# A change to a kernel

A Trainium2 kernel in raw Bass. Each change is traced through the code before it is run; then its result is given, and at the end why.

## The inputs

From the reference program:

~~~python
kernel_name = 'mk_seq_preln_d2_jaxref_r8_5a2305'
~~~

The reference program's inputs, by name, type and shape:

~~~text
L0_attn_x: float32 [8, 256, 128]
L0_attn_Wq: float32 [128, 128]
L0_attn_Wk: float32 [128, 128]
L0_attn_Wv: float32 [128, 128]
L0_attn_Wo: float32 [128, 128]
L0_attn_gate_w: float32 [8]
L0_ffn_W1: float32 [128, 512]
L0_ffn_b1: float32 [512]
L0_ffn_W2: float32 [512, 128]
L0_ffn_b2: float32 [128]
L1_attn_ln_g: float32 [128]
L1_attn_ln_b: float32 [128]
L1_attn_Wq: float32 [128, 128]
L1_attn_bq: float32 [128]
L1_attn_Wk: float32 [128, 128]
L1_attn_bk: float32 [128]
L1_attn_Wv: float32 [128, 128]
L1_attn_bv: float32 [128]
L1_ffn_w_gate: int32 [384, 128]
L1_ffn_w_up: int32 [384, 128]
L1_ffn_w_down: int32 [128, 384]
~~~

## The kernel

This version passes the check below. Parts that the changes do not touch are left out, as marked.

~~~python
from contextlib import ExitStack
import numpy as np
import concourse.bass as bass
from concourse import mybir
ALU = mybir.AluOpType
ACT = mybir.ActivationFunctionType
AX = mybir.AxisListType
F32 = mybir.dt.float32
F16 = mybir.dt.float16
BF16 = mybir.dt.bfloat16
I32 = mybir.dt.int32
U32 = mybir.dt.uint32
P = 128
B, S, D = 8, 256, 128
H, HD = 16, 8
TPB = S // P
INTER = 512
NI = INTER // P
HIDDEN = 384
NG = HIDDEN // P
HC = H // 2
LAM = 0.1
HADAMARD = 0.05
EPS = 1e-5
TWO_ONES = 0x3C003C00
SCALE = 1.0 / 127.0
QSCALE = 1.0 / float(np.sqrt(HD))
MROW = 96
RING = 8
ORDER = tuple((n // B, n % B) for n in range(2 * B))
NPH = len(ORDER)
PV = (6, 10, 14)
EARLY = 3
WARM = 20
STEP = ({"oT0": (1, 4), "norm_o": (1, 5), "zg": (1, 6), "z": (1, 7), "zT": (1, 9), "wo": (1, 10), "add_wo": (1, 11),
         "norm1": (1, 12), "xT1": (1, 15), "h0": (2, 1), "relu0": (2, 2), "relu1": (2, 4), "xb": (2, 4), "h1": (2, 5),
         "relu2": (2, 6), "relu3": (2, 7), "fa": (2, 7), "f": (2, 8), "add_f": (2, 9), "bn2": (2, 13), "norm2": (3, 2),
         "xT2": (3, 10), "copy_xT2": (3, 11), "q1": (3, 13), "qk1": (3, 13), "copy_q1": (3, 14), "copy_k1": (3, 14),
         "hi1": (4, 1), "lo1": (4, 10), "v1": (4, 0)},
        {"bv": (0, 10), "oT1": (1, 4), "norm_o": (1, 5), "res": (1, 6), "bn3": (1, 7), "norm3": (1, 8), "xT3": (1, 13), "hi3": (1, 13),
         "lo3": (1, 14), "gu0": (2, 2), "th0": (2, 2), "hidden0": (2, 3), "gu1": (2, 5), "th1": (2, 5), "hidden1": (2, 6),
         "gu2": (2, 9), "th2": (2, 9), "hidden2": (2, 10),
         "dn": (2, 13), "add_dn": (2, 14)})
STEP_OF = {(0, B - 1): {"xT2": (3, 7), "copy_xT2": (3, 8), "q1": (4, 7), "qk1": (4, 7), "copy_q1": (4, 8), "copy_k1": (4, 8),
                        "hi1": (4, 13), "lo1": (4, 14)},
           (1, B - 2): {"oT1": (1, 4), "norm_o": (1, 4), "res": None, "res_v": (1, 4), "bn3": (1, 5), "norm3": None,
                        "rstd3": (1, 5), "norm3_v": (1, 7), "xT3": (1, 12), "hi3": (1, 11), "lo3": (1, 11), "gu0": (1, 15),
                        "gu1": (1, 15), "gu2": (1, 15), "th0": (1, 13), "th1": (1, 14), "th2": (1, 15), "hidden0": (1, 15),
                        "hidden1": (1, 15), "hidden2": (1, 15), "dn": (2, 5), "add_dn": (2, 8)},
           (1, B - 1): {"oT1": (1, 4), "norm_o": (1, 4), "res": None, "res_v": (1, 5), "bn3": (1, 6), "norm3": None,
                        "rstd3": (1, 6), "norm3_v": (1, 7), "xT3": (1, 9), "hi3": (1, 9), "lo3": (1, 10), "gu0": (1, 11),
                        "gu1": (1, 11), "gu2": (1, 11), "th0": (1, 12), "th1": (1, 12), "th2": (1, 12), "hidden0": (1, 13),
                        "hidden1": (1, 13), "hidden2": (1, 13), "dn": (1, 14), "add_dn": (1, 15)}}
BANK = {"oT0": 6, "wo": 7, "xT1": 7, "h0": 7, "h1": 7, "f": 6, "xT2": 6, "qk1": 6,
        "oT1": 6, "xT3": 7, "gu0": 7, "gu1": 7, "gu2": 7, "dn": 6}
BANK_OF = {(1, B - 2): {"oT1": 6, "xT3": 2, "gu0": 7, "gu1": 2, "gu2": 6, "dn": 2},
           (1, B - 1): {"oT1": 7, "xT3": 3, "gu0": 0, "gu1": 1, "gu2": 4, "dn": 5}}
LAST_T = (3, 4, 0, 1)
STAGE_A = {3: dict(bn=None, norm=None, xT=-8, q=-6, k=-5, v=-3, rot_q=-4, rot_k=-3, sq_q=-4, sq_k=-2, hi=-1, lo=1),
           4: dict(bn=-2, norm=0, xT=3, q=5, k=6, v=7, rot_q=7, rot_k=8, sq_q=8, sq_k=10, hi=12, lo=14),
           5: dict(bn=6, norm=10, xT=13, q=15, k=17, v=18, rot_q=18, rot_k=20, sq_q=19, sq_k=21, hi=22, lo=24),
           6: dict(bn=18, norm=22, xT=27, q=28, k=29, v=30, rot_q=30, rot_k=32, sq_q=31, sq_k=33, hi=35, lo=37),
           7: dict(bn=34, norm=39, xT=43, q=44, k=45, v=46, rot_q=46, rot_k=52, sq_q=47, sq_k=53, hi=55, lo=57)}
A_BANK = {3: (6, 6, 7, 6), 4: (6, 6, 7, 6), 5: (6, 7, 6, 7), 6: (6, 6, 7, 6), 7: (6, 6, 7, 6)}
LOADS = {(L, b): (L * B + b - 2, "mid") for L in range(2) for b in range(B) if (L, b) > (0, 1)}
def phase(i):
    return ORDER[i] if 0 <= i < NPH else (None, None)
def when(L, b):
    return ORDER.index((L, b))
def slot_of(L, name, b):
    at = STEP_OF.get((L, b), {}).get(name, STEP[L].get(name)) if L is not None else None
    return None if at is None else H * (when(L, b) + at[0]) + at[1]
def due(L, name, i, s):
    return [b for b in range(B) if slot_of(L, name, b) == H * i + s]
def m1_slot(i):
    return 1 if phase(i - 4)[0] == 1 else 0
def m0_slot(i):
    return 10 if phase(i - 1)[0] == 1 else 9
def last_pv_slot(i):
    return 1 if phase(i - 1)[0] == 1 else 2
def bank_uses():
    uses = []
    for b in range(EARLY):
        p = b % 2
        uses += [(-100 + 4 * b + n, k, (name, b)) for n, (name, k) in
                 enumerate((("xT0", p), ("q", 2 + 3 * p), ("k", 3 + 3 * p), ("v0", 4 + 3 * p)))]
    for b, a in STAGE_A.items():
        uses += [(a[step], k, (name, b)) for name, step, k in zip(("xT0", "q", "k", "v0"), ("xT", "q", "k", "v"), A_BANK[b])]
    for i in range(NPH):
        uses += [(H * (i - 1) + m0_slot(i - 1), 6 if phase(i - 3)[0] == 1 else 7, ("mr0", i)), (H * i + m1_slot(i), 6, ("mr1", i))]
        L, b = ORDER[i]
        uses += [(slot_of(L, name, b), BANK_OF.get((L, b), BANK)[name], (name, b)) for name in BANK if name in STEP[L]]
    place, count, ahead = {}, [0] * 8, [0] * 8
    for at, k, name in sorted(uses):
        count[k] += 1
        place[name] = (k, count[k])
        if at < H:
            ahead[k] = count[k]
    return place, ahead
def head_of_slot(s):
    return 2 * (4 * (s // 8) + s % 4) + (s % 8) // 4
def program(nc, x, w0, tab, small, w1, wint, ident, masks, out):
    with ExitStack() as ctx:
        def sb(name, shape, dt=F32):
            return ctx.enter_context(nc.sbuf_tensor(name, shape, dt))
        def sem(name):
            return ctx.enter_context(nc.semaphore(name))
        scr = [nc.dram_tensor("scr0", [B, 2, 4, P, S], F16, kind="Internal").ap(),
               nc.dram_tensor("scr1", [B, 2, 2, P, S], F16, kind="Internal").ap()]
        NS = [4, 2]
        xs = sb("xs", [P, B * TPB, D])
        W0 = sb("W0", [P, 6 * D + INTER + NI * D])
        TAB = sb("TAB", [P, 2, 2 * S])
        SM = sb("SM", [P, 4 * D + NI + 5])
        W1 = sb("W1", [P, 3 * D])
        WI = sb("WI", [P, 3 * HIDDEN], I32)
        IDF = sb("IDF", [P, P])
        MSF = sb("MSF", [P, 2, P])
        JUNK = sb("JUNK", [P, 3, 3, P], BF16)
        WGU = sb("WGU", [P, 2 * HIDDEN], F16)
        WD = sb("WD", [P, NG, D])
# ... lines 122 to 127 left out
        EPSC = sb("EPSC", [P, 3, TPB])
        NMN = sb("NMN", [P, 4, 2, TPB])
        ZO = sb("ZO", [P, 3])
        STAT = sb("STAT", [P, 4, 2, TPB, 6])
        MV = sb("MV", [P, 4, 2, TPB, 2])
        VE = sb("VE", [P, 4, 2, TPB])
        RS = sb("RS", [P, 4, 2, TPB])
        HOLD = sb("HOLD", [P, 8])
        HELD = sb("HELD", [P, H])
        HELN = sb("HELN", [P, 4, 2])
        XN = [[sb(f"XN{n}{p}", [P, TPB, D]) for p in range(2)] for n in range(4)]
        XT = [[sb(f"XT{n}{p}", [P, S]) for p in range(2)] for n in range(3)]
        XHL = [sb(f"XHL{p}", [P, 2, S], F16) for p in range(2)]
        TQ = [sb(f"TQ{p}", [P, 2, 2 * S]) for p in range(2)]
        QR = [sb(f"QR{p}", [P, 2, 2, S]) for p in range(2)]
        PR = [sb(f"PR{p}", [P, 2, 4, S], F16) for p in range(2)]
        QR1 = [sb(f"QR1{p}", [P, 2, S]) for p in range(2)]
        PR1 = [sb(f"PR1{p}", [P, 2, 2, S], F16) for p in range(2)]
        VA = sb("VA", [P, B * TPB, D])
        VP = [sb(f"VP{p}", [P, TPB, H * 32]) for p in range(2)]
        QS = [sb(f"QS{p}", [P, H, S], F16) for p in range(2)]
        KS = [sb(f"KS{p}", [P, H, S], F16) for p in range(2)]
        PB = sb("PB", [P, RING, 2 * S])
        NM = [sb(f"NM{p}", [P, H, 2]) for p in range(2)]
        MT = [[sb(f"MT{p}{c}", [HC, S], F16) for c in range(2)] for p in range(2)]
        OT = [[sb(f"OT{p}{c}", [P, S]) for c in range(2)] for p in range(2)]
        REC = sb("REC", [P, 16, 2])
        Y = sb("Y", [P, TPB * D])
        ZG = sb("ZG", [P, TPB * D])
        Z = sb("Z", [P, TPB * D])
        ZT = sb("ZT", [P, S])
        HR = sb("HR", [P, NI, S])
        TH = [sb(f"TH{j}", [P, S]) for j in range(NG)]
        GA = [sb(f"GA{j}", [P, S]) for j in range(2)]
        HG = sb("HG", [P, NG, S])
        bank = [ctx.enter_context(nc.psum_tensor(f"bank{n}", [P, 512], F32)) for n in range(8)]
        SB_, TB_, VB_ = bank[0:3], bank[3:5], bank[5]
        place, used = bank_uses()
        s_x = [sem(f"x_loaded_{n}") for n in range(4)]
        s_id, s_wqk, s_wv, s_tab = sem("identity_loaded"), sem("w0_qk_loaded"), sem("w0_v_loaded"), sem("rope_tables_loaded")
        s_msf, s_sm, s_w0 = sem("masks_loaded"), sem("small_loaded"), sem("rest_of_w0_loaded")
# ... lines 169 to 183 left out
        s_rstd = [sem(f"rstd_{n}") for n in range(4)]
        s_xd = sem("normed_0_first")
        s_xn = [sem(f"normed_{n}") for n in range(4)]
# ... lines 187 to 193 left out
        s_mi = [sem(f"maxima_in_{c}") for c in range(2)]
# ... lines 195 to 204 left out
        def filled(name, b):
            k, n = place[name, b]
            return s_fill[k], n
        def emptied(name, b):
            k, n = place[name, b]
            return s_free[k], n
        def empties(name, b):
            return s_free[place[name, b][0]], 1
        def psum(name, b):
            return bank[place[name, b][0]]
        def xt_(b):
            return xs[:, b * TPB:(b + 1) * TPB, :]
        def va_(b):
            return VA[:, b * TPB:(b + 1) * TPB, :]
        def halves(t):
            return t[:, 0:S].rearrange("q (t d) -> q t d", t=TPB)
        def upper(t):
            return t[:, S:2 * S].rearrange("q (t d) -> q t d", t=TPB)
        def row(r):
            return r.rearrange("q (o d) -> q o d", o=1).to_broadcast([P, TPB, D])
        @block.sync
        def _(sp):
            x_tiles = x.rearrange("b (t p) d -> p (b t) d", p=P)
            def load_x(n, lo, hi):
                sp.dma_start(xs[:, lo * TPB:hi * TPB], x_tiles[:, lo * TPB:hi * TPB]).then_inc(s_x[n], 16)
            load_x(0, 0, 1)
            sp.dma_start(IDF[:, :], ident).then_inc(s_id, 16)
            sp.dma_start(W0[:, 0:4 * D], w0[:, 0:4 * D]).then_inc(s_wqk, 16)
            load_x(1, 1, 2)
            sp.dma_start(TAB[:, :, :], tab).then_inc(s_tab, 16)
            sp.dma_start(W0[:, 4 * D:5 * D], w0[:, 4 * D:5 * D]).then_inc(s_wv, 16)
            load_x(2, 2, 4)
            sp.dma_start(MSF[:, :, :], masks).then_inc(s_msf, 16)
            load_x(3, 4, 8)
            sp.dma_start(SM[:, :], small).then_inc(s_sm, 16)
            sp.dma_start(W0[:, 5 * D:], w0[:, 5 * D:]).then_inc(s_w0, 16)
            sp.dma_start(W1[:, :], w1).then_inc(s_w1, 16)
            sp.dma_start(WI[:, :], wint).then_inc(s_wi, 16)
            def load_stack(L, b, c):
                p, R = b % 2, NS[L] * HD
                h = R // 2
                cs = slice(HC * c, HC * (c + 1))
                if (L, b) < (0, 2):
                    sp.wait_ge(s_init[p], 2)
                    sp.wait_ge(s_ones[p], 1)
                else:
                    sp.wait_ge(s_t, H * (when(L, b) - 2) + HC * (c + 1))
                if L == 1 and b < 2:
                    n = (NS[0] - NS[1]) * HD * 3 // 2
                    sp.dma_start(KS[p][R + h:R + h + n, cs], QS[p][MROW + 1:MROW + 1 + n, cs]).then_inc(s_st[L][p][c], 16)
                sq, sk = [scr[L][b:b + 1, n].rearrange("o s (d h) t -> (o s d) h t", h=H) for n in range(2)]
                sp.wait_ge(s_scr[L][p][0], 16 * (b // 2 + 1))
                sp.dma_start(QS[p][0:R, cs], sq[:, cs]).then_inc(s_st[L][p][c], 16)
                sp.dma_start(QS[p][R:R + h, cs], sq[0:h, cs]).then_inc(s_st[L][p][c], 16)
                sp.wait_ge(s_scr[L][p][1], 16 * (b // 2 + 1))
                sp.dma_start(KS[p][0:h, cs], sk[0:h, cs]).then_inc(s_st[L][p][c], 16)
                sp.dma_start(KS[p][h:h + R, cs], sk[:, cs]).then_inc(s_st[L][p][c], 16)
            def store0(b):
                for n in range(2):
                    sp.wait_ge(s_lo, 2 * b + n + 1)
                    sp.dma_start(scr[0][b:b + 1, n].rearrange("o s f t -> f (o s) t"),
                                 PR[b % 2][:, n]).then_inc(s_scr[0][b % 2][n], 16)
            def store1(b):
                sp.wait_ge(s_lo1, b + 1)
                for n in range(2):
                    sp.dma_start(scr[1][b:b + 1, n].rearrange("o s f t -> f (o s) t"),
                                 PR1[b % 2][:, n]).then_inc(s_scr[1][b % 2][n], 16)
            def load_max(i, c):
                L, b = ORDER[i]
                sp.wait_ge(*emptied(f"mr{c}", i))
                sp.dma_start(QS[b % 2][MROW:MROW + 1, HC * c:HC * (c + 1), :], MT[i % 2][c][:, :]).then_inc(s_mi[c], 16)
            def store_out(b):
                sp.wait_ge(*emptied("dn", b))
                sp.dma_start(out[b:b + 1].rearrange("o (t p) d -> p (o t) d", p=P), xt_(b)).then_inc(s_out, 16)
            store0(0)
            for c in range(2):
                load_stack(0, 0, c)
# ... lines 282 to 286 left out
            for i in range(-1, NPH + 3):
# ... lines 288 to 309 left out
                for (L, b), (j, place_) in LOADS.items():
                    if j == i and place_ == "late":
                        load_stack(L, b, 0)
            sp.wait_ge(s_out, 16 * B)
        @block.gpsimd
        def _(pool):
            for n, v in enumerate((EPS, -0.5, -1.0)):
                pool.memset(EPSC[:, n], v).then_inc(s_eps, 1)
            pool.wait_ge(s_eps, 3)
            pool.memset(KS[0][MROW:P].bitcast(U32), TWO_ONES).then_inc(s_ones[0], 1)
            pool.wait_ge(s_ones[0], 1)
            def rstd(n, b):
                p, chain = b % 2, s_rstd[n]
                pool.wait_ge(s_var[n], b + 1)
                pool.tensor_tensor(VE[:, n, p], MV[:, n, p, :, 1], EPSC[:, 0], ALU.add).then_inc(chain, 1)
                pool.tensor_tensor(NMN[:, n, p], MV[:, n, p, :, 0], EPSC[:, 2], ALU.mult).then_inc(chain, 1)
                pool.wait_ge(chain, 3 * b + 2)
                pool.tensor_tensor(RS[:, n, p], VE[:, n, p], EPSC[:, 1], ALU.pow).then_inc(chain, 1)
            def norm(n, b):
                p = b % 2
                rstd(n, b)
                pool.wait_ge(s_rstd[n], 3 * b + 3)
                for t in range(TPB):
                    ins = pool.tensor_scalar(XN[n][p][:, t], xs[:, b * TPB + t], NMN[:, n, p, t:t + 1],
                                             RS[:, n, p, t:t + 1], ALU.add, ALU.mult)
                ins.then_inc(s_xn[n], 1)
            def rotate(b, n):
                pool.wait_ge(*emptied("qk"[n], b))
                if b >= 2:
                    pool.wait_ge(s_lo, 2 * b - 2)
                p = b % 2
                pool.tensor_tensor(QR[p][:, n, 0], TQ[p][:, n, 0:S], TQ[p][:, n, S:2 * S], ALU.add).then_inc(s_rot, 1)
# ... lines 342 to 354 left out
            def cut(i, s):
                pool.wait_ge(s_e, H * i + s + 1)
                pool.tensor_tensor(HELD[:, s:s + 1], EPSC[:, 0, 0:1], EPSC[:, 0, 0:1], ALU.add)
                r = s % RING
                pr = PB[:, r - 1:r + 1].rearrange("q u (n k) -> q (u n) k", n=2)[:, :, 0:P]
                pool.affine_select(out=pr, in_=pr, compare_op=ALU.is_ge, fill=0.0, base=0, pattern=[[0, 4], [1, P]],
                                   channel_multiplier=-1).then_inc(s_cut, 1)
# ... lines 362 to 371 left out
            for i in range(-1, NPH + 2):
                for s in range(H):
                    if phase(i)[0] == 0 and s % 2 == 1:
                        cut(i, s)
                    for b in due(0, "zg", i, s):
                        pool.wait_ge(*emptied("oT0", b))
                        pool.tensor_tensor(halves(ZG), halves(Y), row(gate_row), ALU.mult).then_inc(s_zg, 1)
                    for b in due(1, "res", i, s):
                        pool.wait_ge(*emptied("oT1", b))
                        pool.wait_ge(s_bv, b + 1)
                        pool.tensor_tensor(xt_(b), xt_(b), halves(Y), ALU.add).then_inc(s_res, 1)
                    for b in due(1, "norm3", i, s):
                        norm(3, b)
                    for b in due(1, "rstd3", i, s):
                        rstd(3, b)
                    for b in due(0, "norm1", i, s):
                        norm(1, b)
                    for b in due(0, "xb", i, s):
                        pool.wait_ge(s_xn[1], b + 1)
                        pool.tensor_tensor(xt_(b), xt_(b), row(b2_row), ALU.add).then_inc(s_xb, 1)
                    for b in due(0, "norm2", i, s):
                        norm(2, b)
                    for b in due(1, "bv", i, s):
                        pool.wait_ge(s_xn[2], b + 1)
                        pool.tensor_tensor(xt_(b), xt_(b), row(bv_row), ALU.add).then_inc(s_bv, 1)
                    for b in due(0, "lo1", i, s):
                        pool.wait_ge(s_hi1, b + 1)
                        pool.tensor_tensor(PR1[b % 2][:, :, 1], QR1[b % 2][:, :, :], PR1[b % 2][:, :, 0],
                                           ALU.subtract).then_inc(s_lo1, 1)
                    if s == 8 and i + 1 < NPH:
                        spread_v(i + 1)
# ... lines 403 to 416 left out
        def _(act):
            act.wait_ge(s_zo, 3)
            def fill(dst, k):
                shape = list(dst.shape)
                src = ZO[0:shape[0], k:k + 1]
                return act.copy(dst, src.to_broadcast(shape))
            def clear(t, done):
                fill(t.rearrange("q h t -> q (h t)").bitcast(F32), 0).then_inc(done, 1)
            def copy_xt(b):
                act.wait_ge(*filled("xT0", b))
                act.copy(XT[0][b % 2][:, :], psum("xT0", b)[:, 0:S]).then_inc(*empties("xT0", b))
            def square(b, n):
                p = b % 2
                act.wait_ge(s_rot, 2 * b + n + 1)
                act.activation(QR[p][:, n, 1], QR[p][:, n, 0], ACT.Square,
                               scale=float(np.sqrt(LAM / QSCALE)) if n == 0 else 1.0).then_inc(s_sq, 1)
            def copy_v(b):
                act.wait_ge(*filled("v0", b))
                act.copy(va_(b), halves(psum("v0", b))).then_inc(*empties("v0", b))
            def high(b, n):
                p = b % 2
                if b >= 2:
                    act.wait_ge(s_scr[0][p][n], 16 * (b // 2))
                act.wait_ge(s_sq, 2 * b + n + 1)
                act.copy(PR[p][:, n, 0:2], QR[p][:, n]).then_inc(s_hi, 1)
            clear(QS[0][:, :, :], s_init[0])
            clear(KS[0][0:MROW], s_init[0])
            copy_xt(0)
            fill(KS[1][MROW:P].rearrange("q h t -> q (h t)").bitcast(F32), 2).then_inc(s_ones[1], 1)
            copy_xt(1)
            for b in range(EARLY):
# ... lines 448 to 455 left out
            def scored(i, s):
                return bank[LAST_T[s % 4]] if i == NPH - 1 else TB_[s % 2]
            def exp(i, s):
                act.wait_ge(s_t, H * i + s + 1)
                if 4 * i + s // 4 >= 2:
                    act.wait_ge(s_pv, 4 * i + s // 4 - 1)
                n = 384 if ORDER[i][0] == 0 else 512
                act.activation(PB[:, s % RING, 0:n], scored(i, s)[:, 0:n], ACT.Exp).then_inc(s_e, 1)
            def row_max(i, c):
                act.wait_ge(*filled(f"mr{c}", i))
                act.copy(MT[i % 2][c][:, :], psum(f"mr{c}", i)[0:HC, 0:S]).then_inc(*empties(f"mr{c}", i))
            def evac_o(i, c):
                act.wait_ge(s_pv, 4 * i + 2 * c + 2)
                act.copy(OT[i % 2][c][:, :], VB_[:, 0:S]).then_inc(s_o, 1)
            def relu(b, n):
                m = psum(f"h{n // 2}", b)
                if n % 2 == 0:
                    act.wait_ge(*filled(f"h{n // 2}", b))
                ins = act.activation(HR[:, n], m[:, (n % 2) * S:(n % 2 + 1) * S], ACT.Relu, bias=b1_col[:, n:n + 1])
                if n % 2 == 1:
                    ins.then_inc(*empties(f"h{n // 2}", b))
            for i in range(-1, NPH + 2):
                for s in range(H):
                    if s == last_pv_slot(i) + 1 and 0 <= i - 1 < NPH:
                        evac_o(i - 1, 1)
                    for b in due(0, "copy_xT2", i, s):
                        act.wait_ge(*filled("xT2", b))
                        act.activation(XT[2][b % 2][:, :], psum("xT2", b)[:, 0:S], ACT.Identity, bias=b_col,
                                       scale=g_col).then_inc(*empties("xT2", b))
                    if 0 <= i < NPH:
                        exp(i, s)
                    if s == 11 and 0 <= i < NPH:
                        evac_o(i, 0)
                    for b in due(0, "v1", i, s):
                        act.wait_ge(*filled("mr1", i))
                        act.copy(va_(b), upper(psum("mr1", i)))
                    if s == m1_slot(i) and 0 <= i < NPH:
                        row_max(i, 1)
# ... lines 494 to 501 left out
                    for b in due(0, "xT1", i, s):
                        act.wait_ge(*filled("xT1", b))
                        act.copy(XT[1][b % 2][:, :], psum("xT1", b)[:, 0:S]).then_inc(*empties("xT1", b))
                    for b in due(0, "copy_q1", i, s):
                        act.wait_ge(*filled("qk1", b))
# ... lines 507 to 509 left out
                    for b in due(0, "copy_k1", i, s):
                        act.activation(QR1[b % 2][:, 1], psum("qk1", b)[:, S:2 * S], ACT.Identity,
                                       bias=bk_col).then_inc(*empties("qk1", b))
                    for b in due(0, "hi1", i, s):
                        if b >= 2:
                            for n in range(2):
                                act.wait_ge(s_scr[1][b % 2][n], 16 * (b // 2))
                        act.wait_ge(*emptied("qk1", b))
                        act.copy(PR1[b % 2][:, :, 0], QR1[b % 2][:, :, :]).then_inc(s_hi1, 1)
                    for b in due(1, "hi3", i, s):
                        act.wait_ge(*filled("xT3", b))
                        act.copy(XHL[b % 2][:, 0], psum("xT3", b)[:, 0:S]).then_inc(s_xhi, 1)
                    for j in range(NG):
                        for b in due(1, f"th{j}", i, s):
                            act.wait_ge(*filled(f"gu{j}", b))
                            act.activation(TH[j][:, :], psum(f"gu{j}", b)[:, 0:S], ACT.Tanh, scale=0.5 * SCALE).then_inc(s_th, 1)
                    for b, a in STAGE_A.items():
                        if a["xT"] == H * i + s:
# ... lines 528 to 537 left out
        def _(dve):
# ... lines 539 to 541 left out
            dve.memset(ZO[:, 2:3].bitcast(U32), TWO_ONES).then_inc(s_zo, 1)
            dve.memset(QS[1][:, :].bitcast(U32), 0).then_inc(s_init[1], 1)
            def held(k):
                dve.memset(HOLD[:, k:k + 1], 0.0)
            def variance(n, b):
                p, chain = b % 2, s_stat[n]
                for t in range(TPB):
                    dve.bn_stats(STAT[:, n, p, t], xs[:, b * TPB + t]).then_inc(chain, 1)
                dve.wait_ge(chain, TPB * (b + 1))
                held(n)
                for t in range(TPB):
                    ins = dve.bn_aggr(MV[:, n, p, t], STAT[:, n, p, t])
                ins.then_inc(s_var[n], 1)
            def normalise(b):
                p = b % 2
                dve.wait_ge(s_rstd[0], 3 * b + 3)
                for t in range(TPB):
                    ins = dve.tensor_scalar(XN[0][p][:, t], xs[:, b * TPB + t], MV[:, 0, p, t, 0:1], RS[:, 0, p, t:t + 1],
                                            ALU.subtract, ALU.mult)
                ins.then_inc(s_xd, 1)
            def normalise3(b):
                p = b % 2
                dve.wait_ge(s_rstd[3], 3 * b + 3)
                for t in range(TPB):
                    ins = dve.tensor_scalar(XN[3][p][:, t], xs[:, b * TPB + t], MV[:, 3, p, t, 0:1], RS[:, 3, p, t:t + 1],
                                            ALU.subtract, ALU.mult)
                ins.then_inc(s_xn[3], 1)
            def product(b, n):
                p, name = b % 2, "qk"[n]
                dve.wait_ge(*filled(name, b))
                dve.tensor_tensor(TQ[p][:, n], psum(name, b)[:, :], TAB[:, n], ALU.mult).then_inc(*empties(name, b))
            def low(b, n):
                p = b % 2
                dve.wait_ge(s_hi, 2 * b + n + 1)
                dve.tensor_tensor(PR[p][:, n, 2:4], QR[p][:, n], PR[p][:, n, 0:2], ALU.subtract).then_inc(s_lo, 1)
            dve.wait_ge(s_x[0], 16)
            variance(0, 0)
            dve.memset(KS[1][0:MROW, 0:HC].bitcast(U32), 0)
            normalise(0)
            dve.wait_ge(s_x[1], 16)
            variance(0, 1)
            dve.memset(KS[1][0:MROW, HC:H].bitcast(U32), 0).then_inc(s_init[1], 1)
            normalise(1)
            dve.wait_ge(s_tab, 16)
            product(0, 0)
            dve.wait_ge(s_x[2], 16)
            variance(0, 2)
            product(0, 1)
            low(0, 0)
            product(1, 0)
            low(0, 1)
            normalise(2)
            product(1, 1)
            variance(0, 3)
            low(1, 0)
            low(1, 1)
            for n in range(2):
                product(2, n)
# ... lines 600 to 602 left out
            def maximum(i, s):
                g = H * i + s
                m, o = NM[i % 2], SB_[g % 3]
                dve.wait_ge(s_s, g + 1)
                if ORDER[i][0] == 0:
                    dve.tensor_tensor_reduce(JUNK[:, g % 3, 0], o[:, 0:P], MSF[:, 1], -1.0, 3e38, ALU.add, ALU.min,
                                             accum_out=m[:, s, 0:1])
                    dve.tensor_tensor_reduce(JUNK[:, g % 3, 1:3], o[:, P:3 * P].rearrange("q (n k) -> q n k", n=2), MSF[:, :], -1.0,
                                             3e38, ALU.add, ALU.min, accum_out=m[:, s, 1:2]).then_inc(s_mx, 1)
                else:
                    dve.tensor_reduce(m[:, s, 0:2], o[:, :].rearrange("q (n k) -> q n k", n=2), AX.X, ALU.max,
                                      negate=True).then_inc(s_mx, 1)
            def norm_o(L, c):
                o = psum(f"oT{L}", c)[:, :].rearrange("q (n r) -> q n r", r=32)
                dve.wait_ge(*filled(f"oT{L}", c))
                dve.reciprocal(REC[:, :, :], o[:, :, 16:18]).then_inc(s_rec[L], 1)
                dve.wait_ge(s_rec[L], c + 1)
                dve.tensor_tensor(Y[:, :].rearrange("q (n e d) -> q n e d", e=2, d=HD),
                                  o[:, :, 0:16].rearrange("q n (e d) -> q n e d", e=2),
                                  REC[:, :, :].rearrange("q n (e o) -> q n e o", o=1).to_broadcast([P, 16, 2, HD]),
                                  ALU.mult).then_inc(*empties(f"oT{L}", c))
            def add_stream(name, c):
                dve.wait_ge(*filled(name, c))
                dve.tensor_tensor(xt_(c), xt_(c), halves(psum(name, c)), ALU.add).then_inc(*empties(name, c))
            def hidden(c, j):
                m = psum(f"gu{j}", c)
                dve.wait_ge(s_th, NG * c + j + 1)
                dve.scalar_tensor_tensor(out=GA[j % 2][:, :], in0=TH[j][:, :], scalar=1.0, in1=m[:, 0:S],
                                         op0=ALU.add, op1=ALU.mult).then_inc(s_ga, 1)
                dve.wait_ge(s_ga, NG * c + j + 1)
                dve.tensor_tensor(HG[:, j], GA[j % 2][:, :], m[:, S:2 * S], ALU.mult).then_inc(*empties(f"gu{j}", c))
            for i in range(-1, NPH + 2):
                for s in range(H):
                    if i + 1 < NPH:
                        maximum(i + 1, s)
                    for L in range(2):
                        for b in due(L, "norm_o", i, s):
                            norm_o(L, b)
                    for b in due(0, "z", i, s):
                        dve.wait_ge(s_zg, b + 1)
                        dve.scalar_tensor_tensor(out=Z[:, :], in0=ZG[:, :], scalar=1.0, in1=Y[:, :],
                                                 op0=ALU.add, op1=ALU.mult).then_inc(s_z, 1)
                    for b in due(1, "res_v", i, s):
                        dve.wait_ge(s_bv, b + 1)
                        dve.wait_ge(*emptied("oT1", b))
                        dve.tensor_tensor(xt_(b), xt_(b), halves(Y), ALU.add).then_inc(s_res, 1)
                    for b in due(1, "bn3", i, s):
                        dve.wait_ge(s_res, b + 1)
                        held(7)
                        variance(3, b)
                    for b in due(1, "norm3_v", i, s):
                        normalise3(b)
                    for b in due(0, "add_f", i, s):
                        dve.wait_ge(s_xb, b + 1)
                        add_stream("f", b)
                    for b in due(0, "add_wo", i, s):
                        add_stream("wo", b)
                        dve.wait_ge(*emptied("wo", b))
                        held(5)
                        variance(1, b)
                    for b in due(0, "bn2", i, s):
                        dve.wait_ge(*emptied("f", b))
                        held(6)
                        variance(2, b)
                    for b in due(1, "lo3", i, s):
                        dve.wait_ge(s_xhi, b + 1)
                        dve.tensor_tensor(XHL[b % 2][:, 1], psum("xT3", b)[:, 0:S], XHL[b % 2][:, 0],
                                          ALU.subtract).then_inc(*empties("xT3", b))
                    for j in range(NG):
                        for b in due(1, f"hidden{j}", i, s):
# ... lines 673 to 686 left out
                    if i == 0 and s == 4:
                        dve.wait_ge(s_sm, 16)
                        dve.tensor_scalar(bqs_col, bq_col, QSCALE, None, ALU.mult).then_inc(s_prep, 1)
                        dve.tensor_scalar(gate_row, gate_row, HADAMARD, None, ALU.mult).then_inc(s_prep, 1)
                    if i == 2 and s == 1:
                        dve.wait_ge(s_wi, 16)
                        dve.tensor_copy(WGU[:, :], WI[:, 0:2 * HIDDEN]).then_inc(s_wprep, 1)
                    if i == 2 and s == 12:
                        dve.tensor_scalar(WD[:, :, :], WI[:, 2 * HIDDEN:].rearrange("p (n d) -> p n d", n=NG),
                                          0.5 * SCALE * SCALE * SCALE, None, ALU.mult).then_inc(s_wprep, 1)
        @block.tensor
        def _(pe):
            count = [0] * 8
            def into(name, b):
                k, n = place[name, b]
                count[k] += 1
                assert count[k] == n, (name, b)
                if n > 1:
                    pe.wait_ge(s_free[k], n - 1)
                return bank[k]
            def fills(name, b):
                return s_fill[place[name, b][0]], 1
            def norm_t(name, n, b):
                m = into(name, b)
                for t in range(TPB):
                    ins = pe.transpose(m[:, t * P:(t + 1) * P], XN[n][b % 2][:, t], IDF[:, :])
                ins.then_inc(*fills(name, b))
            def norm_t0(b):
                if b < EARLY:
                    pe.wait_ge(s_xd, b + 1)
                else:
                    pe.wait_ge(s_xn[0], b + 1 - EARLY)
                norm_t("xT0", 0, b)
            def project(b, n):
                pe.wait_ge(*emptied("xT0", b))
                m = into("qk"[n], b)
                for half, w in enumerate(((wq, wrq), (wk, wrk))[n]):
                    ins = pe.matmul(m[:, half * S:(half + 1) * S], w, XT[0][b % 2][:, :], start=True, stop=True)
                ins.then_inc(*fills("qk"[n], b))
            def project_v(b):
                m = into("v0", b)
                for t in range(TPB):
                    ins = pe.matmul(m[:, t * D:(t + 1) * D], XT[0][b % 2][:, t * P:(t + 1) * P], wv, start=True, stop=True)
                ins.then_inc(*fills("v0", b))
            pe.wait_ge(s_warm, 1)
            for _ in range(WARM):
# ... lines 733 to 746 left out
            def scores(i, s):
                (L, b), g = ORDER[i], H * i + s
                p = b % 2
                if s % HC == 0:
                    pe.wait_ge(s_st[L][p][s // HC], 64 * (b // 2 + 1) + 16 * L)
                if g >= 3:
                    pe.wait_ge(s_mx, g - 2)
# ... lines 754 to 758 left out
                    pe.matmul(o[:, 0:S], q[:, 0:P], k[:, :], start=True, stop=True)
                    ins = pe.matmul(o[:, S:2 * S], q[:, P:2 * P], k[:, :], start=True, stop=True)
                ins.then_inc(s_s, 1)
            def max_rows(i, c, m):
                pe.wait_ge(s_mx, H * i + HC * (c + 1))
                cs = slice(HC * c, HC * (c + 1))
                pe.transpose(m[0:HC, 0:P], NM[i % 2][:, cs, 0], IDF[:, :])
                pe.transpose(m[0:HC, P:2 * P], NM[i % 2][:, cs, 1], IDF[:, :]).then_inc(*fills(f"mr{c}", i))
            def shifted(i, s):
                (L, b), g = ORDER[i], H * i + s
                if s % HC == 0:
                    pe.wait_ge(s_mi[s // HC], 16 * (i + 1))
                o = TB_[s % 2]
                if i == NPH - 1:
                    o = bank[LAST_T[s % 4]]
                    if s in (2, 3):
                        pe.wait_ge(s_mx, H * NPH)
                    else:
                        pe.wait_ge(s_e, g - 1 if s < 2 else g - 3)
                elif g >= 2:
                    pe.wait_ge(s_e, g - 1)
                q, k = QS[b % 2][:, s], KS[b % 2][:, s]
                pe.matmul(o[:, 0:S], k[:, 0:P], q[:, :], start=True, stop=True)
                if L == 0:
                    ins = pe.matmul(o[:, S:S + P], k[:, P:2 * P], q[:, P:2 * P], start=True, stop=True)
                else:
                    ins = pe.matmul(o[:, S:2 * S], k[:, P:2 * P], q[:, :], start=True, stop=True)
                ins.then_inc(s_t, 1)
            def pv(i, g):
                L, b = ORDER[i]
                if L == 0:
                    pe.wait_ge(s_cut, HC * b + 2 * g + 2)
                else:
                    pe.wait_ge(s_e, H * i + 4 * g + 4)
# ... lines 793 to 807 left out
            def turn_o(L, c):
                i = when(L, c)
                pe.wait_ge(s_o, 2 * i + 2)
                m = into(f"oT{L}", c)
                for t in range(TPB):
                    for k in range(2):
                        ins = pe.transpose(m[:, (2 * t + k) * P:(2 * t + k + 1) * P],
                                           OT[i % 2][k][:, t * P:(t + 1) * P], IDF[:, :])
                ins.then_inc(*fills(f"oT{L}", c))
            def turn_z(c, m):
                pe.wait_ge(s_z, c + 1)
                for t in range(TPB):
                    pe.transpose(m[:, S + t * P:S + (t + 1) * P], Z[:, t * D:(t + 1) * D], IDF[:, :])
            def project_o(c):
                pe.wait_ge(*emptied("mr0", when(0, c) + 2))
                m = into("wo", c)
                for t in range(TPB):
                    ins = pe.matmul(m[:, t * D:(t + 1) * D], ZT[:, t * P:(t + 1) * P], wo, start=True, stop=True)
                ins.then_inc(*fills("wo", c))
            def ffn0_in(c, h):
                pe.wait_ge(*emptied("xT1", c))
                m = into(f"h{h}", c)
                for j in range(2):
                    n = 2 * h + j
                    ins = pe.matmul(m[:, j * S:(j + 1) * S], wi1[:, n * P:(n + 1) * P], XT[1][c % 2][:, :],
                                    start=True, stop=True)
                ins.then_inc(*fills(f"h{h}", c))
            def ffn0_out(c, h):
                if h == 0:
                    m = into("f", c)
                else:
                    pe.wait_ge(*emptied("h1", c))
                    m = psum("f", c)
                for t in range(TPB):
                    for n in (2 * h, 2 * h + 1):
                        ins = pe.matmul(m[:, t * D:(t + 1) * D], HR[:, n, t * P:(t + 1) * P], wi2[:, n],
                                        start=(t == 0 and n == 0), stop=(n == NI - 1), skip_group_check=True)
                if h == 1:
                    ins.then_inc(*fills("f", c))
            def project1(c, n):
                if n == 0:
                    pe.wait_ge(*emptied("xT2", c))
                    m = into("qk1", c)
                else:
                    m = psum("qk1", c)
                ins = pe.matmul(m[:, n * S:(n + 1) * S], W1[:, n * D:(n + 1) * D], XT[2][c % 2][:, :], start=True, stop=True)
                if n == 1:
                    ins.then_inc(*fills("qk1", c))
            def project1_v(c, m):
                pe.wait_ge(*emptied("xT2", c))
                for t in range(TPB):
                    pe.matmul(m[:, S + t * D:S + (t + 1) * D], XT[2][c % 2][:, t * P:(t + 1) * P], W1[:, 2 * D:3 * D],
                              start=True, stop=True)
            def ffn1_in(c, j):
                if j == 0:
                    pe.wait_ge(*emptied("xT3", c))
                if c >= B - 2:
                    pe.wait_ge(s_mx, H * NPH)
                if c == B - 1:
                    pe.wait_ge(s_e, H * NPH)
                m = into(f"gu{j}", c)
                for n in range(2):
                    w = WGU[:, n * HIDDEN + j * P:n * HIDDEN + (j + 1) * P]
                    for k in range(2):
                        ins = pe.matmul(m[:, n * S:(n + 1) * S], w, XHL[c % 2][:, k], start=(k == 0), stop=(k == 1))
                ins.then_inc(*fills(f"gu{j}", c))
            def ffn1_out(c):
                m = into("dn", c)
                for n in range(NG):
                    pe.wait_ge(*emptied(f"gu{n}", c))
                    for t in range(TPB):
                        ins = pe.matmul(m[:, t * D:(t + 1) * D], HG[:, n, t * P:(t + 1) * P], WD[:, n],
                                        start=(t == 0 and n == 0), stop=(n == NG - 1), skip_group_check=True)
                ins.then_inc(*fills("dn", c))
            for i in range(-1, NPH + 2):
                if i == 0:
                    for k in range(3, 6):
                        pe.wait_ge(s_free[k], used[k])
# ... lines 886 to 891 left out
                for s in range(H):
# ... lines 893 to 915 left out
                    for b in due(0, "xT1", i, s):
                        pe.wait_ge(s_xn[1], b + 1)
                        norm_t("xT1", 1, b)
                    for h in range(2):
# ... lines 920 to 924 left out
                    for b in due(0, "xT2", i, s):
                        pe.wait_ge(s_xn[2], b + 1)
                        norm_t("xT2", 2, b)
                    for n, name in enumerate(("q1", "qk1")):
# ... lines 929 to 946 left out
def _program_inputs(inputs):
# ... lines 948 to 963 left out
    def rows(v):
        return np.broadcast_to(v[None, :], (P, D))
    def col(v):
        return v.reshape(-1, P).T
    small = np.concatenate([rows(np.tile(a["L0_attn_gate_w"], H)), rows(a["L0_ffn_b2"]), rows(a["L1_attn_bv"]),
# ... lines 969 to 977 left out
def kernel(**inputs):
    from concourse import bacc
    from concourse.bass_utils import run_bass_kernel_spmd
    nc = bacc.Bacc("TRN2", target_bir_lowering=False, num_devices=1)
    arrays = _program_inputs(inputs)
    args = {n: nc.dram_tensor(f"in_{n}", v.shape, mybir.dt.from_np(v.dtype), kind="ExternalInput").ap()
            for n, v in arrays.items()}
    out = nc.dram_tensor("out_x", (B, S, D), F32, kind="ExternalOutput").ap()
    program(nc, *args.values(), out)
    r = run_bass_kernel_spmd(nc, [{f"in_{n}": v for n, v in arrays.items()}], core_ids=[0])
    return r.results[0]["out_x"]
~~~

## The check

Each version is built for the chip and then run in the instruction-level simulator with its race detector on. The run must end, and the outputs must be finite and agree with the reference within bounds. A version can fail by a data race, a semaphore race, a deadlock, NaN or inf, wrong values, a read of memory that it has not written, or a refusal by the build. The simulator fills memory that was never written with NaN and refuses most reads of bytes that still belong to an earlier tile.

## Change 1, to the kernel above

~~~diff
--- before.py
+++ after.py
@@ -33,8 +33,8 @@
 EARLY = 3
 WARM = 20
 STEP = ({"oT0": (1, 4), "norm_o": (1, 5), "zg": (1, 6), "z": (1, 7), "zT": (1, 9), "wo": (1, 10), "add_wo": (1, 11),
-         "norm1": (1, 12), "xT1": (1, 15), "h0": (2, 1), "relu0": (2, 2), "relu1": (2, 4), "xb": (2, 4), "h1": (2, 5),
-         "relu2": (2, 6), "relu3": (2, 7), "fa": (2, 7), "f": (2, 8), "add_f": (2, 9), "bn2": (2, 13), "norm2": (3, 2),
+         "rstd1": (1, 12), "norm1": (1, 13), "xT1": (2, 0), "h0": (2, 2), "relu0": (2, 3), "relu1": (2, 4), "xb": (2, 4),
+         "h1": (2, 6), "relu2": (2, 7), "relu3": (2, 8), "fa": (2, 8), "f": (2, 9), "add_f": (2, 10), "bn2": (3, 0), "norm2": (3, 2),
          "xT2": (3, 10), "copy_xT2": (3, 11), "q1": (3, 13), "qk1": (3, 13), "copy_q1": (3, 14), "copy_k1": (3, 14),
          "hi1": (4, 1), "lo1": (4, 10), "v1": (4, 0)},
         {"bv": (0, 10), "oT1": (1, 4), "norm_o": (1, 5), "res": (1, 6), "bn3": (1, 7), "norm3": (1, 8), "xT3": (1, 13), "hi3": (1, 13),
@@ -43,18 +43,20 @@
          "dn": (2, 13), "add_dn": (2, 14)})
 STEP_OF = {(0, B - 1): {"xT2": (3, 7), "copy_xT2": (3, 8), "q1": (4, 7), "qk1": (4, 7), "copy_q1": (4, 8), "copy_k1": (4, 8),
                         "hi1": (4, 13), "lo1": (4, 14)},
+           (1, B - 3): {"dn": (3, 5), "add_dn": (3, 7)},
            (1, B - 2): {"oT1": (1, 4), "norm_o": (1, 4), "res": None, "res_v": (1, 4), "bn3": (1, 5), "norm3": None,
                         "rstd3": (1, 5), "norm3_v": (1, 7), "xT3": (1, 12), "hi3": (1, 11), "lo3": (1, 11), "gu0": (1, 15),
-                        "gu1": (1, 15), "gu2": (1, 15), "th0": (1, 13), "th1": (1, 14), "th2": (1, 15), "hidden0": (1, 15),
-                        "hidden1": (1, 15), "hidden2": (1, 15), "dn": (2, 5), "add_dn": (2, 8)},
+                        "gu1": (2, 2), "gu2": (2, 4), "th0": (1, 15), "th1": (2, 3), "th2": (2, 4), "hidden0": (2, 0),
+                        "hidden1": (2, 7), "hidden2": (2, 9), "dn": (2, 12), "add_dn": (2, 14)},
            (1, B - 1): {"oT1": (1, 4), "norm_o": (1, 4), "res": None, "res_v": (1, 5), "bn3": (1, 6), "norm3": None,
-                        "rstd3": (1, 6), "norm3_v": (1, 7), "xT3": (1, 9), "hi3": (1, 9), "lo3": (1, 10), "gu0": (1, 11),
+                        "rstd3": (1, 6), "norm3_v": (1, 8), "xT3": (1, 9), "hi3": (1, 9), "lo3": (1, 10), "gu0": (1, 11),
                         "gu1": (1, 11), "gu2": (1, 11), "th0": (1, 12), "th1": (1, 12), "th2": (1, 12), "hidden0": (1, 13),
                         "hidden1": (1, 13), "hidden2": (1, 13), "dn": (1, 14), "add_dn": (1, 15)}}
 BANK = {"oT0": 6, "wo": 7, "xT1": 7, "h0": 7, "h1": 7, "f": 6, "xT2": 6, "qk1": 6,
         "oT1": 6, "xT3": 7, "gu0": 7, "gu1": 7, "gu2": 7, "dn": 6}
-BANK_OF = {(1, B - 2): {"oT1": 6, "xT3": 2, "gu0": 7, "gu1": 2, "gu2": 6, "dn": 2},
-           (1, B - 1): {"oT1": 7, "xT3": 3, "gu0": 0, "gu1": 1, "gu2": 4, "dn": 5}}
+BANK_OF = {(1, B - 3): {**BANK, "gu1": 2},
+           (1, B - 2): {"oT1": 6, "xT3": 2, "gu0": 7, "gu1": 2, "gu2": 4, "dn": 2},
+           (1, B - 1): {"oT1": 7, "xT3": 3, "gu0": 0, "gu1": 1, "gu2": 3, "dn": 5}}
 LAST_T = (3, 4, 0, 1)
 STAGE_A = {3: dict(bn=None, norm=None, xT=-8, q=-6, k=-5, v=-3, rot_q=-4, rot_k=-3, sq_q=-4, sq_k=-2, hi=-1, lo=1),
            4: dict(bn=-2, norm=0, xT=3, q=5, k=6, v=7, rot_q=7, rot_k=8, sq_q=8, sq_k=10, hi=12, lo=14),
@@ -149,7 +151,7 @@
         KS = [sb(f"KS{p}", [P, H, S], F16) for p in range(2)]
         PB = sb("PB", [P, RING, 2 * S])
         NM = [sb(f"NM{p}", [P, H, 2]) for p in range(2)]
-        MT = [[sb(f"MT{p}{c}", [HC, S], F16) for c in range(2)] for p in range(2)]
+        MT = [[sb(f"MT{p}{c}", [HC * TPB, P], F16) for c in range(2)] for p in range(2)]
         OT = [[sb(f"OT{p}{c}", [P, S]) for c in range(2)] for p in range(2)]
         REC = sb("REC", [P, 16, 2])
         Y = sb("Y", [P, TPB * D])
@@ -159,7 +161,7 @@
         HR = sb("HR", [P, NI, S])
         TH = [sb(f"TH{j}", [P, S]) for j in range(NG)]
         GA = [sb(f"GA{j}", [P, S]) for j in range(2)]
-        HG = sb("HG", [P, NG, S])
+        HG = [sb(f"HG{p}", [P, NG, S]) for p in range(2)]
         bank = [ctx.enter_context(nc.psum_tensor(f"bank{n}", [P, 512], F32)) for n in range(8)]
         SB_, TB_, VB_ = bank[0:3], bank[3:5], bank[5]
         place, used = bank_uses()
@@ -272,7 +274,8 @@
             def load_max(i, c):
                 L, b = ORDER[i]
                 sp.wait_ge(*emptied(f"mr{c}", i))
-                sp.dma_start(QS[b % 2][MROW:MROW + 1, HC * c:HC * (c + 1), :], MT[i % 2][c][:, :]).then_inc(s_mi[c], 16)
+                row = QS[b % 2][MROW:MROW + 1, HC * c:HC * (c + 1), :].rearrange("o h (t q) -> o (h t) q", t=TPB)
+                sp.dma_start(row, MT[i % 2][c][:, :]).then_inc(s_mi[c], 16)
             def store_out(b):
                 sp.wait_ge(*emptied("dn", b))
                 sp.dma_start(out[b:b + 1].rearrange("o (t p) d -> p (o t) d", p=P), xt_(b)).then_inc(s_out, 16)
@@ -384,8 +387,8 @@
                         norm(3, b)
                     for b in due(1, "rstd3", i, s):
                         rstd(3, b)
-                    for b in due(0, "norm1", i, s):
-                        norm(1, b)
+                    for b in due(0, "rstd1", i, s):
+                        rstd(1, b)
                     for b in due(0, "xb", i, s):
                         pool.wait_ge(s_xn[1], b + 1)
                         pool.tensor_tensor(xt_(b), xt_(b), row(b2_row), ALU.add).then_inc(s_xb, 1)
@@ -463,7 +466,7 @@
                 act.activation(PB[:, s % RING, 0:n], scored(i, s)[:, 0:n], ACT.Exp).then_inc(s_e, 1)
             def row_max(i, c):
                 act.wait_ge(*filled(f"mr{c}", i))
-                act.copy(MT[i % 2][c][:, :], psum(f"mr{c}", i)[0:HC, 0:S]).then_inc(*empties(f"mr{c}", i))
+                act.copy(MT[i % 2][c][:, :], psum(f"mr{c}", i)[0:HC * TPB, 0:P]).then_inc(*empties(f"mr{c}", i))
             def evac_o(i, c):
                 act.wait_ge(s_pv, 4 * i + 2 * c + 2)
                 act.copy(OT[i % 2][c][:, :], VB_[:, 0:S]).then_inc(s_o, 1)
@@ -484,7 +487,7 @@
                                        scale=g_col).then_inc(*empties("xT2", b))
                     if 0 <= i < NPH:
                         exp(i, s)
-                    if s == 11 and 0 <= i < NPH:
+                    if s == 12 and 0 <= i < NPH:
                         evac_o(i, 0)
                     for b in due(0, "v1", i, s):
                         act.wait_ge(*filled("mr1", i))
@@ -552,20 +555,13 @@
                 for t in range(TPB):
                     ins = dve.bn_aggr(MV[:, n, p, t], STAT[:, n, p, t])
                 ins.then_inc(s_var[n], 1)
-            def normalise(b):
+            def normalise(n, b, done):
                 p = b % 2
-                dve.wait_ge(s_rstd[0], 3 * b + 3)
-                for t in range(TPB):
-                    ins = dve.tensor_scalar(XN[0][p][:, t], xs[:, b * TPB + t], MV[:, 0, p, t, 0:1], RS[:, 0, p, t:t + 1],
+                dve.wait_ge(s_rstd[n], 3 * b + 3)
+                for t in range(TPB):
+                    ins = dve.tensor_scalar(XN[n][p][:, t], xs[:, b * TPB + t], MV[:, n, p, t, 0:1], RS[:, n, p, t:t + 1],
                                             ALU.subtract, ALU.mult)
-                ins.then_inc(s_xd, 1)
-            def normalise3(b):
-                p = b % 2
-                dve.wait_ge(s_rstd[3], 3 * b + 3)
-                for t in range(TPB):
-                    ins = dve.tensor_scalar(XN[3][p][:, t], xs[:, b * TPB + t], MV[:, 3, p, t, 0:1], RS[:, 3, p, t:t + 1],
-                                            ALU.subtract, ALU.mult)
-                ins.then_inc(s_xn[3], 1)
+                ins.then_inc(done, 1)
             def product(b, n):
                 p, name = b % 2, "qk"[n]
                 dve.wait_ge(*filled(name, b))
@@ -577,11 +573,11 @@
             dve.wait_ge(s_x[0], 16)
             variance(0, 0)
             dve.memset(KS[1][0:MROW, 0:HC].bitcast(U32), 0)
-            normalise(0)
+            normalise(0, 0, s_xd)
             dve.wait_ge(s_x[1], 16)
             variance(0, 1)
             dve.memset(KS[1][0:MROW, HC:H].bitcast(U32), 0).then_inc(s_init[1], 1)
-            normalise(1)
+            normalise(0, 1, s_xd)
             dve.wait_ge(s_tab, 16)
             product(0, 0)
             dve.wait_ge(s_x[2], 16)
@@ -590,7 +586,7 @@
             low(0, 0)
             product(1, 0)
             low(0, 1)
-            normalise(2)
+            normalise(0, 2, s_xd)
             product(1, 1)
             variance(0, 3)
             low(1, 0)
@@ -630,7 +626,7 @@
                 dve.scalar_tensor_tensor(out=GA[j % 2][:, :], in0=TH[j][:, :], scalar=1.0, in1=m[:, 0:S],
                                          op0=ALU.add, op1=ALU.mult).then_inc(s_ga, 1)
                 dve.wait_ge(s_ga, NG * c + j + 1)
-                dve.tensor_tensor(HG[:, j], GA[j % 2][:, :], m[:, S:2 * S], ALU.mult).then_inc(*empties(f"gu{j}", c))
+                dve.tensor_tensor(HG[c % 2][:, j], GA[j % 2][:, :], m[:, S:2 * S], ALU.mult).then_inc(*empties(f"gu{j}", c))
             for i in range(-1, NPH + 2):
                 for s in range(H):
                     if i + 1 < NPH:
@@ -651,7 +647,7 @@
                         held(7)
                         variance(3, b)
                     for b in due(1, "norm3_v", i, s):
-                        normalise3(b)
+                        normalise(3, b, s_xn[3])
                     for b in due(0, "add_f", i, s):
                         dve.wait_ge(s_xb, b + 1)
                         add_stream("f", b)
@@ -660,6 +656,8 @@
                         dve.wait_ge(*emptied("wo", b))
                         held(5)
                         variance(1, b)
+                    for b in due(0, "norm1", i, s):
+                        normalise(1, b, s_xn[1])
                     for b in due(0, "bn2", i, s):
                         dve.wait_ge(*emptied("f", b))
                         held(6)
@@ -762,8 +760,8 @@
             def max_rows(i, c, m):
                 pe.wait_ge(s_mx, H * i + HC * (c + 1))
                 cs = slice(HC * c, HC * (c + 1))
-                pe.transpose(m[0:HC, 0:P], NM[i % 2][:, cs, 0], IDF[:, :])
-                pe.transpose(m[0:HC, P:2 * P], NM[i % 2][:, cs, 1], IDF[:, :]).then_inc(*fills(f"mr{c}", i))
+                pe.transpose(m[0:HC * TPB, 0:P], NM[i % 2][:, cs].rearrange("q h t -> q (h t)"),
+                             IDF[:, :]).then_inc(*fills(f"mr{c}", i))
             def shifted(i, s):
                 (L, b), g = ORDER[i], H * i + s
                 if s % HC == 0:
@@ -861,9 +859,9 @@
             def ffn1_in(c, j):
                 if j == 0:
                     pe.wait_ge(*emptied("xT3", c))
-                if c >= B - 2:
+                if c >= B - 3:
                     pe.wait_ge(s_mx, H * NPH)
-                if c == B - 1:
+                if place[f"gu{j}", c][0] in LAST_T:
                     pe.wait_ge(s_e, H * NPH)
                 m = into(f"gu{j}", c)
                 for n in range(2):
@@ -876,7 +874,7 @@
                 for n in range(NG):
                     pe.wait_ge(*emptied(f"gu{n}", c))
                     for t in range(TPB):
-                        ins = pe.matmul(m[:, t * D:(t + 1) * D], HG[:, n, t * P:(t + 1) * P], WD[:, n],
+                        ins = pe.matmul(m[:, t * D:(t + 1) * D], HG[c % 2][:, n, t * P:(t + 1) * P], WD[:, n],
                                         start=(t == 0 and n == 0), stop=(n == NG - 1), skip_group_check=True)
                 ins.then_inc(*fills("dn", c))
             for i in range(-1, NPH + 2):
~~~

### Trace

**Step 1. Inventory, in diff order.**
- STEP[0]: new "rstd1" (1,12). Moved: norm1 (1,13), xT1 (2,0), h0 (2,2), relu0 (2,3), h1 (2,6), relu2/3 (2,7)/(2,8), fa (2,8), f (2,9), add_f (2,10), bn2 (3,0).
- STEP_OF: L1 b=5 gets dn (3,5), add_dn (3,7). The b=6 tail moves later. For b=7, norm3_v is (1,8).
- BANK_OF: b=5 gu1 in bank 2; b=6 gu2 in bank 4; b=7 gu2 in bank 3.
- MT becomes [16,128] fp16. HG becomes two buffers. load_max, row_max and max_rows use the 16-row layout.
- Pool does only rstd(1,b); DVE does normalise(1,b,s_xn[1]). normalise and normalise3 are merged.
- evac_o(i,0) moves from slot 11 to 12.
- ffn1_in: the s_mx wait now starts at c=5, and the s_e wait depends on the bank being in LAST_T.

**Step 2. Maxima layout.** `NM[i % 2][:, cs].rearrange("q h t -> q (h t)")` is [128,16] and contiguous. The transpose gives rows 2h+t by 128 columns, written to `m[0:HC * TPB, 0:P]` in one bank. ACT copies [16,128] into MT[16,128]. The destination `"o h (t q) -> o (h t) q"` has strides 256 (h) and 128 (t), which merge to 16 runs of 128. Row 2h+t, column q lands at head h, position 128t+q, as before. It stays in partition 96, with 2048 elements on both sides. The local name `row` shadows the helper only inside load_max. One fill and one empty increment remain, so the counts hold. Columns 128..255 are no longer written; is anything reading them? turn_z and project1_v use columns from S=256 and `upper` reads from S, so no.

**Step 3. norm1 on DVE.** DVE (1,11): add_wo, then variance(1,b) increments s_var[1]. Pool (1,12): rstd waits for b+1 and adds 3 to s_rstd[1]. DVE (1,13) waits 3b+3. For b=0 the values are 1 and 3; for b=7, 8 and 24. Every term, the NMN read of MV included, is needed to reach 3b+3, and rstd(b+1) cannot begin before DVE's later variance, so no other increment can meet the wait. MV, written by DVE itself, is ordered through s_var and s_rstd. The XN[1][p] rewrite for b+2 follows add_wo(b+2), whose wo fill comes after PE's xT1(b) transposes. Pool's xb waits `s_xn[1], b + 1`, so it writes the stream after DVE has read it. Could the engines block each other? Pool before slot 12 needs exp(i,11); DVE has already passed maximum(i+1,13), so that supply does not depend on the blocked DVE instruction.

**Step 4. First-layer FFN slots.** For b=0, bank 7 gets xT1 32, h0 34, h1 38, mr0 41, then wo(1) 42 and xT1(1) 48. Stage A uses of bank 7 are 6, 15, 18, 29, 45: no tie. For b=7, xT1 is 144, h0 146, h1 150; mr0(10) is 154 and xT3(0) 157. Bank 6: f(0) is 41, between oT0(1) at 36 and stage A xT(7) at 43. If fa takes the bank at 40, nothing lies between. ffn0_out(h=0) has no wait for HR[0:2]; the earlier `into("h1", c)` needs h0's empty, which relu1 signals, and that closes it. bn2 at (3,0) follows add_f (2,10) and precedes Pool's norm2 (3,2).

**Step 5. evac_o at 12.** exp(i,12) needs s_pv 4i+2, the same count evac_o(i,0) needs. pv group 1 is at PE slot 10 and group 2 at 14. exp(i,12) needs only shifted(i,12), which does not need VB_ to be empty. No cycle on the printed lines; pv's body is left out.

**Step 6. Tail banks.** In phase.slot, bank 2: gu1(5) 15.5, xT3(6) 15.12, gu1(6) 16.2, dn(6) 16.12. Bank 7: gu0(5) 15.2, gu2(5) 15.9, gu0(6) 15.15, oT1(7) 16.4. Bank 6: dn(4) 14.13, mr1(15) 15.1, oT1(6) 15.4, dn(5) 16.5. Bank 4: gu2(6) 16.4. Bank 3: xT3(7) 16.9, gu2(7) 16.11. Is bank 2 clear of score reads at 15.5? gu0(5) already waited s_mx 256. The last phase's shifted scores use 3, 4, 0, 1, and gu2(6) and all of b=7's gu banks are in LAST_T, so they wait s_e 256. xT3(7) in bank 3 has no such wait, but PE's turn_o(7) waited s_o 32, which ACT raises after exp(15,15).

**Step 7. Tail temporaries.** TH[1] for b=7 is written at 16.12 from bank 1, while hidden1(6) reads it at 16.7 from bank 2. Does anything order them? gu0(7) waits emptied xT3(7), raised by lo3 at DVE 16.10, after hidden1(6) and hidden2(6) in DVE's strict FIFO. The th then waits for the gu fill, which closes it. TH[2] for b=6: gu0(6) on bank 7 waited for hidden2(5). TH[1] for b=5: gu0(5) waited bank 7's older empties, hidden1(4) among them. The s_th and s_ga orders stay 0,1,2 per b, with b=6's last at 16.9 before b=7 at 16.13.

**Step 8. HG.** Blocks 5 and 7 share HG[1]. dn(5) reads at 16.5; DVE's add_dn(5) at 16.7 waits for its fill before hidden0(7) at 16.13. HG[0]: dn(4) was consumed by add_dn(4) at 14.14, before hidden0(6) at 16.0. With a single HG, hidden0(6) would have preceded dn(5); the second buffer answers that.

**Step 9. Tail liveness.** DVE in phase 16: hidden0(6) 0, norm_o(7) 4, res_v 5, bn3 6, hidden1(6) and add_dn(5) 7, norm3_v 8, hidden2(6) 9, lo3 10, hidden(7) 13, add_dn(6) 14, add_dn(7) 15. Each PE producer sits at the same slot or earlier: gu1(6) 2, oT1(7), gu2(6) 4, dn(5) 5, xT3(7) 9, gu(7) 11, dn(6) 12, dn(7) 14. Phase 16 is inside range(-1, 18). The call sites of store_out and of the PE slot bodies are left out, so their order is not judged.

**Step 10. Space.** HG adds 3072 bytes per partition and MT gives back 1024. The printed tensors total roughly 176 KB against about 208 KiB, far from the limit.

**Step 11. Weighing.** No fault follows from the printed lines. The riskiest new access is ACT's write of TH[1] for block 7 beside DVE's late hidden1(6); `pe.wait_ge(*emptied("xT3", c))` closes it. A remaining doubt is the left-out slot order on PE and SP. The forecast is a pass.

Verdict before the run: it passes the check (chance of passing: 87 in 100).

### Result

The version passed the check.

## Why change 1 passed

A near version deadlocked:

~~~text
DeadlockException: Deadlock detected!
simulate(): machine quiescent with 21 timeline(s) still parked — deadlock:
  core 0 I-2276: parked on SemWait { wait: SyncWait { sync_type: semaphore, id: 118, ant_name: Some("bank3_filled"), wait_mode: sem_ge_imm, wait_value: Some(3), wait_reg: None }, receive_overhead_ns: 8 }
  core 0 I-3515: parked on SemWait { wait: SyncWait { sync_type: semaphore, id: 121, ant_name: Some("bank6_filled"), wait_mode: sem_ge_imm, wait_value: Some(82), wait_reg: None }, receive_overhead_ns: 7 }
[cut]
~~~

From that version to this one:

~~~diff
--- before.py
+++ after.py
@@ -56,6 +56,6 @@
         "oT1": 6, "xT3": 7, "gu0": 7, "gu1": 7, "gu2": 7, "dn": 6}
 BANK_OF = {(1, B - 3): {**BANK, "gu1": 2},
-           (1, B - 2): {"oT1": 6, "xT3": 2, "gu0": 7, "gu1": 2, "gu2": 6, "dn": 2},
-           (1, B - 1): {"oT1": 7, "xT3": 3, "gu0": 0, "gu1": 1, "gu2": 4, "dn": 5}}
+           (1, B - 2): {"oT1": 6, "xT3": 2, "gu0": 7, "gu1": 2, "gu2": 4, "dn": 2},
+           (1, B - 1): {"oT1": 7, "xT3": 3, "gu0": 0, "gu1": 1, "gu2": 3, "dn": 5}}
 LAST_T = (3, 4, 0, 1)
 STAGE_A = {3: dict(bn=None, norm=None, xT=-8, q=-6, k=-5, v=-3, rot_q=-4, rot_k=-3, sq_q=-4, sq_k=-2, hi=-1, lo=1),
@@ -862,5 +862,5 @@
                 if c >= B - 3:
                     pe.wait_ge(s_mx, H * NPH)
-                if c == B - 1:
+                if place[f"gu{j}", c][0] in LAST_T:
                     pe.wait_ge(s_e, H * NPH)
                 m = into(f"gu{j}", c)
~~~

The easiest place to break is the order of fills and empties in a shared PSUM bank at the tail. `into` waits for the bank's previous use to be emptied, and PE and DVE each run in order.

In the near version `gu2` of block 6 had bank 6 at 16.4, just before `dn` of block 5 at 16.5. Recounted from `bank_uses`, these are uses 81 and 82. PE's `into("dn", 5)` waits for `s_free[6]` to reach 81, which `hidden(6, 2)` raises on DVE at 16.9. DVE first meets `add_dn` of block 5 at 16.7, which needs the dn fill: `bank6_filled` at 82, likely I-3515. That is a cycle. With PE stuck, `xT3` of block 7, the third use of bank 3, never arrives. I-2276, waiting for `bank3_filled` at 3, is likely its `hi3` on ACT.

`"gu2": 4` breaks the cycle: `dn` of block 5 now follows `oT1` of block 6, emptied by `norm_o` at 15.4. Bank 4 holds last-phase scores that exp reads, so `if place[f"gu{j}", c][0] in LAST_T:` adds the `s_e` wait for 256. `gu2` of block 7 goes to bank 3.

The rule comes from the code; the message shows the stall.

On a chip. No chip run of this version is shown, and a pass in the simulator leaves that open.

The trace in hindsight. The forecast was right. Step 6 came nearest: it listed bank 6 as "oT1(6) 15.4, dn(5) 16.5" and tied bank 4 to the `s_e` wait. Step 9 compared producers with DVE slots but did not write which DVE empty each PE `into` needs, the direction that hung the near version. Step 11 named the TH[1] write as riskiest instead.

Two statements are false. Step 4: "Stage A uses of bank 7 are 6, 15, 18, 29, 45" omits k of block 3 at -5; harmless. Step 5: "exp(i,12) needs only shifted(i,12)"; `exp` also waits for `s_pv` at 4i+2, as the same step says earlier.

Steps 5, 9 and 11 leave pv and slot bodies open; the pass settles that they do not hang in the simulator.

To carry over. When a change moves uses between PSUM banks or slots, find for each refill the instruction that empties the previous use, and check that its in-order engine does not first wait on that same refill. If the new bank held scores, check also for a wait on their last reader.
